# Embedding, attention over 16-token sequences, and a routed mixture-of-experts layer

A Trainium2 kernel in raw Bass, and a series of changes to it. Each change is traced through the code, then its result is given.

The kernel takes 2048 tokens in four chunks of 512 through embedding, attention and eighteen experts, two shared and sixteen routed. PE, ACT, DVE and Pool each walk the same list of steps and meet through semaphores whose counts follow chunks, half chunks, experts or weight blocks, while SP issues the loads. Chunk 0 goes first, as two halves interleaved by `alone()`, and during it ACT (`split_high`) and Pool (`split_low`) split the eighteen expert weight blocks into a high and a low part; the steps of later chunks run in the gaps of the expert loop. The blocks arrive through four slots in `stage_a` and `stage_b`, and `load_expert` refills a slot once `fw_h_done` and `fw_l_done` count both splits of the block in it. `stage_b` lies on the bytes of `hl`, which Pool writes in the expert loop.

## The inputs

The reference program's inputs, by name, type and shape:

~~~text
x: float32 [128, 256, 8]
L0_tok_conv_w: float32 [8, 64, 16]
L0_tok_emb_w: float32 [256, 512]
L0_tok_emb_b: float32 [256]
L0_attn_Wq: float32 [256, 256]
L0_attn_bq: float32 [256]
L0_attn_Wl: float32 [256, 64]
L0_attn_bl: float32 [64]
L0_attn_Wk: float32 [64, 256]
L0_attn_bk: float32 [256]
L0_attn_Wv: float32 [64, 256]
L0_attn_bv: float32 [256]
L0_attn_Wo: float32 [256, 256]
L0_attn_bo: float32 [256]
L0_ffn_router_weight: float32 [16, 256]
L0_ffn_e_bias: float32 [16]
L0_ffn_gate_w: float32 [16, 128, 256]
L0_ffn_up_w: float32 [16, 128, 256]
L0_ffn_down_w: float32 [16, 256, 128]
L0_ffn_sh_gate_w: float32 [256, 256]
L0_ffn_sh_up_w: float32 [256, 256]
L0_ffn_sh_down_w: float32 [256, 256]
~~~

## The kernel

This version passes the check below. Parts that the changes do not touch are left out, as marked.

~~~python
from contextlib import ExitStack
from typing import NamedTuple
import concourse.bass as bass
from concourse import mybir
F32 = mybir.dt.float32
F32R = mybir.dt.float32r
ALU = mybir.AluOpType
ACT = mybir.ActivationFunctionType
AX_X = mybir.AxisListType.X
P = 128
TOK = 2048
SEQ = 16
D = 256
KD = D // P
CH = 512
NCH = TOK // CH
BT = 512 // D
NT = CH // P
Q = 32
NQ = P // Q
NB = 2 * NQ * NT * 2
NE = 16
NSH = 2
NU = NE + NSH
NBUF = 3
LAG = 2
RING = 4
NGRP, TOPG, TOPK = 4, 2, 4
EPG = NE // NGRP
SCALE = 16 ** -0.5
ROUTE_SCALE = 2.5
EPS = 1e-5
C_BQ, C_BL, C_BK, C_BV, C_EVEN, C_ODD, NCOL = 0, 2, 3, 5, 7, 8, 9
W_Q, W_L, W_K, W_V, W_O, W_R, W_END = 0, 512, 768, 1024, 1280, 1792, 1824
ROUTE_OPS = 21
ROUTE_STEP = 22
ROUTE_AT = (0, 1, 14)
BIG = 3.4028234e38
ALONE = [0, 1, 2, 3, 4, 5, 6, 7, 7.5, 8, 9, 10, 11, 11.5, 12, 13, 14, 15, 15.5, 16, 16.5, 17, 18, 19, 20, 21]
OWN_FIRST = {22: 0, 23: 0, 24: 1, 25: 4}
OWN = {24: 1, 25: 3}
NEXT = {0: 5, 1: 6, 2: 8, 3: 9, 4: 11, 5: 12, 6: 13, 7: 15, 7.5: 16, 8: 17, 9: 18, 10: 19, 11: 20, 11.5: 18, 12: 20,
        13: 21, 14: 22, 15: 23, 15.5: 22, 16: 24, 16.5: 25, 17: 26, 18: 28, 19: 29, 20: 31, 21: 33, 22: 34, 23: 35}
SPLIT_HIGH = {3: 3, 5: 2, 8: 3, 10: 2, 13: 1, 16: 2, 17: 1, 18: 2, 20: 2}
SPLIT_LOW = {3: 3, 5: 2, 10: 2, 11.5: 3, 16: 4, 18: 2, 20: 2}
class Part(NamedTuple):
    c: int
    v: int
    t0: int
    nt: int
    first: bool = False
def whole(c):
    return Part(c, c + 1, 0, NT)
HALVES = [Part(0, h, h * BT, BT, True) for h in range(2)]
def alone():
    for i in range(len(ALONE) + 1):
        for h in range(2):
            if 0 <= i - h < len(ALONE):
                yield ALONE[i - h], HALVES[h]
def splits(table, s, x):
    if x.t0:
        return range(0)
    before = sum(n for at, n in table.items() if at < s)
    return range(before, before + table.get(s, 0))
def gap_steps(u, side, own, following, first=False):
    g = 2 * u + side
    return [(n, own) for n, at in (OWN_FIRST if first else OWN).items() if at == g] + \
           [(n, following) for n, at in NEXT.items() if at == g and following is not None]
def tower(nc, x_t, tok_w, attn_w, ffn_w, cols, rows, tri, ident, out_t, comb_d):
    at = {"end": (nc.sbuf_base + 63) // 64 * 64}
    def sb(name, shape, dt=F32, over=None):
        size = 4
        for n in shape[1:]:
            size *= n
        start = at[over] if over else at["end"]
        at[name] = start
        if not over:
            at["end"] += (size + 31) // 32 * 32
        assert start + size <= nc.sbuf_usable_end, (name, start, size)
        return nc.alloc_sbuf_tensor_at(name, shape, dt, offset=start)
    with ExitStack() as ctx:
        def sem(name):
            return ctx.enter_context(nc.semaphore(name))
        def pair(name):
            return sem(name + "0"), sem(name + "1")
        def psum(name, shape):
            return ctx.enter_context(nc.psum_tensor(name, shape, F32))
        ffn_h = sb("ffn_h", [P, NU, 3 * D], F32R)
        ffn_l = sb("ffn_l", [P, NU, 3 * D], F32R)
        aw_h = sb("aw_h", [P, W_R], F32R)
        aw_l = sb("aw_l", [P, W_R], F32R)
        rw_hl = sb("rw_hl", [P, KD, P], F32R)
        w_tok = sb("w_tok", [P, D])
        ident_s = sb("ident_s", [P, P])
        col = sb("col", [P, NCOL])
        bq_s = sb("bq_s", [P, KD])
# ... lines 97 to 134 left out
        hl = sb("hl", [P, NBUF, CH], F32R)
        aw_s = sb("aw_s", [P, W_END], over="h_s")
        at["stage_a"], at["stage_b"] = at["xn2"] + 2 * KD * CH * 4, at["hl"]
        stages = [sb(name, [P, 2, 3 * D], over=name) for name in ("stage_a", "stage_b")]
# ... lines 139 to 142 left out
        def pair_of_banks(m, x):
            if x.first:
                return ((pre, po), (pu, pg))[m][x.t0 // BT]
            return pre
        def bank(name, x):
            first = {"lat": (0, 0), "q0": (0, 1), "q1": (1, 0), "k0": (1, 1), "k1": (0, 0)}
            m, b = (first if x.first else {"lat": (0, 0), "q0": (0, 1), "q1": (0, 0), "k0": (0, 1), "k1": (0, 0)})[name]
            return pair_of_banks(m, x)[:, b, 0:x.nt * P]
        def token_major(x, b=0):
            return pair_of_banks(0, x)[:, :, :].rearrange("p b (t d) -> p (b t) d", d=D)[:, b * BT:b * BT + x.nt, :]
        def blocks(m, x):
            banks = pair_of_banks(1 - m, x)
            return banks[:, :, :].rearrange("p b (n j) -> p (b n) j", j=Q)[:, 0::NT // x.nt, :]
        def block_of(m, x):
            return m * NB // 2 + x.t0 * 2 * NQ
        def these(m, x):
            return slice(block_of(m, x), block_of(m, x) + x.nt * 2 * NQ)
        tok_in, small_in, aw_in, x_in = sem("tok_in"), sem("small_in"), sem("aw_in"), sem("x_in")
        ffn_in = [sem(f"ffn_in{i}") for i in range(RING)]
        consts, wtok_mm, wtok_done = sem("consts"), sem("wtok_mm"), sem("wtok_done")
        aw_h_done, aw_l_done, rw_done = sem("aw_h_done"), sem("aw_l_done"), sem("rw_done")
        fw_h_done, fw_l_done = sem("fw_h_done"), sem("fw_l_done")
        h0_mm, h0_sum, h0_done, h0_bo = sem("h0_mm"), sem("h0_sum"), sem("h0_done"), sem("h0_bo")
        ln_bn, ln_mv, ln_var, ln_rs, ln_xn = (pair(x) for x in ("ln_bn", "ln_mv", "ln_var", "ln_rs", "ln_xn"))
# ... lines 167 to 188 left out
        def par(c):
            return c % 2
        def bc(ap, n):
            return ap.unsqueeze(len(ap.shape)).to_broadcast([*ap.shape, n])
        def stage(u):
            return stages[u % RING // 2][:, u % 2, :]
        def value(eng, n):
            return n if isinstance(n, int) else eng.snap(n)
        def grouped(ap, nt):
            return ap.rearrange("p (b t n) -> p b t n", b=NQ, t=nt)
        def by_group(ap, nt):
            return ap.rearrange("p (t b n) -> p b t n", b=NQ, t=nt)
        @block.sync
        def _(sp):
            def load_expert(u):
                if u >= RING:
                    sp.wait_ge(fw_h_done, u - RING + 1)
                    sp.wait_ge(fw_l_done, u - RING + 1)
                sp.dma_start(stage(u), ffn_w[u]).then_inc(ffn_in[u % RING], 16)
            def load_x(c):
                sp.wait_ge(h0_mm, 2 * c)
                sp.dma_start(x_s[:, :], x_t[:, bass.ds(c * CH, CH)]).then_inc(x_in, 16)
            def store(c):
                sp.wait_ge(out_sb, c + 1)
                sp.dma_start(out_t[:, :, bass.ds(c * CH, CH)], out_s[:, :, :]).then_inc(stored, 16)
            def spread_weights(c, first=False, ahead=True):
                sp.wait_ge(comb_done, c + 1)
                sp.dma_start(comb_d, comb_t[:, :]).then_inc(comb_stored, 16)
                sp.wait_ge(comb_stored, 16 * (c + 1))
                for e in range(NE):
                    if e >= 2 or not first:
                        sp.wait_ge(weighted, c * NU + (NSH + e - 1 if e >= 2 else e - 1))
                    sp.dma_start(wts[:, e % 2, :], comb_d[e:e + 1, :].to_broadcast([P, CH])).then_inc(wts_in[e % 2], 16)
                    if e == 2 and not first:
                        store(c - 1)
                    if e == 4 and ahead:
                        load_x(c + 2)
# ... lines 226 to 230 left out
            sp.dma_start(tri_s[:, :], tri).then_inc(small_in, 16)
            sp.dma_start(aw_s[:, :], attn_w).then_inc(aw_in, 16)
            load_x(1)
            for u in range(NU):
# ... lines 235 to 243 left out
        def _(pe):
            def split_mm(out, w_at, x_at):
                i, n = 0, 3 * KD
                for k in range(KD):
                    for a, b in ((0, 0), (0, 1), (1, 0)):
                        last = pe.matmul(out, w_at(a, k), x_at(b, k), start=i == 0, stop=i == n - 1)
                        i += 1
                return last
            def transpose_xn(i, x):
                for k in range(KD):
                    for t in range(x.nt):
                        last = pe.transpose(pair_of_banks(0, x)[:, k, t * P:(t + 1) * P], xn[:, x.t0 + t, k * P:(k + 1) * P], ident_s[:, :])
                    last.then_inc(xn_tr[i], 1)
            def project(out, w0, stride, cols):
                return split_mm(out, lambda a, k: (aw_h, aw_l)[a][:, w0 + k * stride:w0 + k * stride + P],
                                lambda b, k: xnt[:, b, k, cols])
            def k_half(m, out, cols):
                for i, w in enumerate((aw_h, aw_l)):
                    last = pe.matmul(out, w[:, W_K + m * P:W_K + m * P + P], s1[:, cols], start=i == 0, stop=i == 1)
                last.then_inc(k_mm[m], 1)
            def prefix(s, x):
# ... lines 265 to 282 left out
                if s == 5:
                    if not first:
                        pe.wait_ge(lat_f, v + 1)
                    project(bank("q1", x), W_Q + P, D, cols).then_inc(q_mm[1], 1)
                    pe.wait_ge(lat_l, v + 1)
                    if not first:
                        pe.wait_ge(q_done[0], v + 1)
                    k_half(0, bank("k0", x), cols)
                if s == 6:
                    if not first:
                        pe.wait_ge(q_done[1], v + 1)
                    k_half(1, bank("k1", x), cols)
                if s == 7:
                    if not first:
                        for m in range(KD):
                            pe.wait_ge(k_even[m], v + 1)
                    else:
                        pe.wait_ge(q_done[0], v + 1)
                    for t in range(nt):
                        for i, w in enumerate((aw_h, aw_l)):
                            last = pe.matmul(token_major(x, int(first))[:, t, :], s1[:, (t0 + t) * P:(t0 + t + 1) * P], w[:, W_V:W_V + D],
                                             start=i == 0, stop=i == 1)
                    last.then_inc(v_mm, 1)
                if s in (7.5, 8, 11.5, 12):
# ... lines 307 to 311 left out
                    elif first:
                        pe.wait_ge(k_even[0] if m == 0 else v_done, n)
                    else:
                        pe.wait_ge(v_done if m == 0 else sc_done[0], n)
                    out = blocks(m, x).rearrange("p (g t h) j -> p g t h j", g=NQ, t=nt)
                    if s in (8, 12):
                        pe.wait_ge(sc_row[m], n)
                    for t in range(nt):
                        for b in range(NQ):
                            tok = slice((t0 + t) * P + b * Q, (t0 + t) * P + b * Q + Q)
                            for g in (1, 3) if s in (8, 12) else (0, 2):
                                rows_g = slice(g * Q, g * Q + Q)
                                last = pe.matmul(out[b * Q:b * Q + Q, g, t], q_t[rows_g, m, tok], keo[rows_g, m, :, tok],
                                                 start=True, stop=True, tile_position=(g * Q, b * Q))
                    last.then_inc((sc_mm if s in (8, 12) else sc_row)[m], 1)
                if s in (15.5, 16, 16.5, 17):
                    m = int(s > 16)
                    n = value(pe, v + 1)
                    pe.wait_ge(tok_in, 16)
                    pe.wait_ge(pt_done[m], n)
                    if not first and s in (15.5, 16.5):
                        pe.wait_ge(sc_done[1] if m == 0 else o_done[0], n)
                    out = blocks(m, x).rearrange("p (g t h) j -> p g t h j", g=NQ, t=nt)
                    if s in (16, 17):
                        pe.wait_ge(pv_row[m], n)
                    for t in range(nt):
                        for g in range(NQ):
                            blk = block_of(m, x) + (g * nt + t) * 2
                            for b in (1, 3) if s in (16, 17) else (0, 2):
                                rows_b = slice(b * Q, b * Q + Q)
                                last = pe.matmul(out[g * Q:g * Q + Q, b, t], v_s[rows_b, t0 + t, m * P + g * Q:m * P + g * Q + Q],
                                                 pt[rows_b, blk:blk + 2, :], start=True, stop=True, tile_position=(b * Q, g * Q))
                    last.then_inc((pv_mm if s in (16, 17) else pv_row)[m], 1)
                if s == 18:
                    for m in range(KD):
                        pe.wait_ge(o_hi[m], v + 1)
                        pe.wait_ge(o_lo[m], v + 1)
                    for t in range(nt):
                        last = split_mm(token_major(x)[:, t, :], lambda a, m: oht[:, m, a, (t0 + t) * P:(t0 + t + 1) * P],
                                        lambda b, m: (aw_h, aw_l)[b][:, W_O + m * D:W_O + m * D + D])
                        if t % BT == BT - 1:
                            last.then_inc(wo_mm, 1)
# ... lines 354 to 380 left out
            def residual(c, first):
                if not first:
                    pe.wait_ge(po_free, c)
                pe.wait_ge(h1_done, c + 2)
                for k in range(KD):
                    for t in range(NT):
                        last = pe.matmul(po[:, k, t * P:(t + 1) * P], hres[:, t, k * P:(k + 1) * P], ident_s[:, :],
                                         is_transpose=True, start=t == 0, stop=False, skip_group_check=True)
                last.then_inc(res_mm, 1)
            def ffn_mm(c, u, out, off):
                return split_mm(out, lambda a, k: (ffn_h, ffn_l)[a][:, u, off + k * P:off + k * P + P],
                                lambda b, k: xn2[:, par(c), b, k, :])
            def expert(c, u, following, first=False):
                if first:
                    pe.wait_ge(fw_l_done, u + 1)
                if u > 1 or not first:
                    pe.wait_ge(silu, c * NU + u - 1)
                ffn_mm(c, u, pg[:, u % 2, :], 0).then_inc(g_mm, 1)
                for n, cn in gap_steps(u, 0, c, following, first):
                    prefix(n, whole(cn))
                if u > 1 or not first:
                    pe.wait_ge(gated, c * NU + u - 1)
                ffn_mm(c, u, pu[:, u % 2, :], D).then_inc(u_mm, 1)
                if u == LAG:
                    residual(c, first)
                if u >= LAG:
                    down_mm(c * NU + u - LAG, u - LAG)
                elif not first:
                    down_mm(c * NU + u - LAG, NU + u - LAG)
                for n, cn in gap_steps(u, 1, c, following, first):
                    prefix(n, whole(cn))
            def down_mm(n, u):
                pe.wait_ge(h_lo, n + 1)
                for k in range(KD):
                    for i, (w, x) in enumerate(((ffn_h, hh), (ffn_h, hl), (ffn_l, hh))):
                        last = pe.matmul(po[:, k, :], w[:, u, 2 * D + k * P:2 * D + k * P + P], x[:, u % NBUF, :],
                                         start=False, stop=u == NU - 1 and i == 2, skip_group_check=True)
                last.then_inc(down, 1)
            pe.wait_ge(tok_in, 16)
            for i in range(4):
                last = pe.matmul(pre[i * Q:i * Q + Q, 0, 0:D], emb_s[:, 4 * D + i * Q:4 * D + i * Q + Q], emb_s[:, i * D:i * D + D],
                                 start=True, stop=True)
            last.then_inc(wtok_mm, 1)
            pe.wait_ge(wtok_done, 1)
            pe.wait_ge(small_in, 64)
            for s, x in alone():
                if s == 4:
                    pe.wait_ge(aw_h_done, 1)
                    pe.wait_ge(aw_l_done, 1)
                prefix(s, x)
            for u in range(NU):
                expert(0, u, 1, first=True)
            with pe.Fori(1, NCH - 1) as c:
                for u in range(NU):
                    expert(c, u, c + 1)
            for u in range(NU):
                expert(NCH - 1, u, None)
            for u in range(NU - LAG, NU):
                down_mm((NCH - 1) * NU + u, u)
        @block.scalar
        def _(act):
            def prefix(s, x, early=False):
                c, v, t0, nt, first = x
                cols, tiles = slice(t0 * P, (t0 + nt) * P), slice(t0, t0 + nt)
                if s in (3, 20):
                    i = int(s == 20)
                    if early and i == 1:
                        act.wait_ge(fw_l_done, NU)
                    dst = xnt[:, 0, :, cols] if i == 0 else xn2[:, par(c), 0, :, cols]
                    for k in range(KD):
                        act.wait_ge(xn_tr[i], KD * v + k + 1)
                        act.activation(dst[:, k, :], pair_of_banks(0, x)[:, k, 0:nt * P], ACT.Copy).then_inc(xn_hi[i], 1)
                if s == 4:
                    act.wait_ge(lat_f, v + 1)
                    act.activation(s1[:, cols], tmp[:, cols], ACT.Copy).then_inc(lat_h, 1)
                    if not (first or early):
                        act.wait_ge(stored, 16 * (c - 1))
                if s in (4, 5):
                    m = s - 4
                    act.wait_ge(q_mm[m], v + 1)
                    act.activation(q_t[:, m, cols], bank(f"q{m}", x), ACT.Identity, bias=bq_s[:, m:m + 1], scale=SCALE).then_inc(q_done[m], 1)
                if s in (5, 6):
                    m = s - 5
                    act.wait_ge(k_odd[m], v + 1)
                    act.activation(keo[:, m, 0, cols], bank(f"k{m}", x), ACT.Identity, bias=bk_e[:, m:m + 1], scale=even).then_inc(k_even[m], 1)
                if s == 7:
                    act.wait_ge(v_mm, v + 1)
                    act.activation(v_s[:, tiles, :], token_major(x, int(first)), ACT.Copy).then_inc(v_done, 1)
                if s in (8, 12):
                    m = int(s == 12)
                    act.wait_ge(sc_mm[m], v + 1)
                    if m == 1:
                        act.wait_ge(sc_done[0], v + 1)
                    act.activation(tmp[:, cols].rearrange("p (n j) -> p n j", j=SEQ), blocks(m, x)[:, :, 0:SEQ], ACT.Identity, bias=0.0, scale=even)\
                       .then_inc(sc_t[m], 1)
                if s in (9, 13):
                    m = int(s == 13)
                    act.wait_ge(sm_sub[m], v + 1)
                    act.activation(sd[:, these(m, x), :], sd[:, these(m, x), :], ACT.Exp).then_inc(sm_exp[m], 1)
                if s in (16, 17):
                    m = s - 16
                    act.wait_ge(pv_mm[m], v + 1)
                    if m == 1:
                        act.wait_ge(o_lo[0], v + 1)
                    act.activation(tmp[:, cols].rearrange("p (n j) -> p n j", j=Q), blocks(m, x)[:, 1::2, :], ACT.Identity,
                                   bias=col[:, C_BV + m:C_BV + m + 1], scale=odd).then_inc(pv_t[m], 1)
                    act.wait_ge(o_done[m], v + 1)
                    act.activation(by_group(oht[:, m, 0, cols], nt), grouped(of[:, m, cols], nt), ACT.Copy).then_inc(o_hi[m], 1)
                if s == 21:
                    act.wait_ge(lg_mm, v + 1)
                    act.activation(tmp[0:2 * NE, cols], pair_of_banks(0, x)[0:2 * NE, 0, 0:nt * P], ACT.Copy).then_inc(lg_sb, 1)
                if s == 22:
                    act.wait_ge(lg_tr, c + 1)
                    act.activation(rt[:, 0:2, :].rearrange("p a n -> p (a n)"), pre[:, 1, 0:NT * 2 * NE], ACT.Copy).then_inc(lg_tok, 1)
                    act.wait_ge(route, ROUTE_OPS * c + 1)
                    act.activation(rt[:, 3, :], rt[:, 2, :], ACT.Exp, scale=-1.0).then_inc(lg_exp, 1)
                if s == 25:
                    act.wait_ge(comb_tr, c + 1)
                    act.activation(comb_t[:, :], pre[0:NE, 0, :], ACT.Copy).then_inc(comb_done, 1)
            def finish(c, last=False):
                act.wait_ge(down, NU * (c + 1))
                if last:
                    act.wait_ge(stored, 16 * (NCH - 1))
                act.activation(out_s[:, :, :], po[:, :, :], ACT.Copy).then_inc(out_sb, 1)
                act.wait_ge(out_sb, c + 1)
                act.sem_inc(po_free, 1)
            def expert(c, u, following, first=False):
                if u == LAG and not first:
                    finish(c - 1)
                act.wait_ge(g_mm, c * NU + u + 1)
                if u > 0 or not first:
                    act.wait_ge(gated, c * NU + u)
                act.activation(sg[:, :], pg[:, u % 2, :], ACT.Silu).then_inc(silu, 1)
                for n, cn in gap_steps(u, 0, c, following, first):
                    prefix(n, whole(cn), early=first)
                act.wait_ge(weighted, c * NU + u + 1)
                if u >= NBUF or not first:
                    act.wait_ge(down, c * NU + u - NBUF + 1)
                act.activation(hh[:, u % NBUF, :], h_s[:, u % NBUF, :], ACT.Copy).then_inc(h_hi, 1)
                for n, cn in gap_steps(u, 1, c, following, first):
                    prefix(n, whole(cn), early=first)
            def split_high(u):
                act.wait_ge(ffn_in[u % RING], 16 * (u // RING + 1))
                act.activation(ffn_h[:, u, :], stage(u), ACT.Copy).then_inc(fw_h_done, 1)
            act.wait_ge(wtok_mm, 1)
            act.activation(w_tok[:, :], pre[:, 0, 0:D], ACT.Copy).then_inc(wtok_done, 1)
            act.wait_ge(aw_in, 16)
            act.activation(aw_h[:, :], aw_s[:, 0:W_R], ACT.Copy).then_inc(aw_h_done, 1)
            for s, x in alone():
                for u in splits(SPLIT_HIGH, s, x):
                    split_high(u)
                prefix(s, x)
# ... lines 533 to 541 left out
        def _(dve):
            def norm_stats(i, x):
                for t in range(x.t0, x.t0 + x.nt):
                    last = dve.bn_stats(bn[:, t, :], hres[:, t, :])
                last.then_inc(ln_bn[i], 1)
                n = value(dve, x.v + 1)
                dve.wait_ge(small_in, 64)
                dve.wait_ge(ln_bn[i], n)
                for t in range(x.t0, x.t0 + x.nt):
                    last = dve.bn_aggr(mv[:, t, :], bn[:, t, :])
                last.then_inc(ln_mv[i], 1)
            def norm_apply(i, x):
                dve.wait_ge(ln_rs[i], x.v + 1)
                for t in range(x.t0, x.t0 + x.nt):
                    last = dve.tensor_scalar(xn[:, t, :], hres[:, t, :], mv[:, t, 0:1], rstd[:, 2, t:t + 1], ALU.subtract, ALU.mult)
                last.then_inc(ln_xn[i], 1)
            def prefix(s, x):
                c, v, t0, nt, first = x
                cols, tiles = slice(t0 * P, (t0 + nt) * P), slice(t0, t0 + nt)
                if s == 0:
                    if not first:
                        dve.wait_ge(res_mm, c)
                    for b in range(nt // BT):
                        tiles, there = slice(t0 + b * BT, t0 + b * BT + BT), slice(b * BT, b * BT + BT)
                        dve.wait_ge(h0_mm, 2 * c + t0 // BT + b + 1)
                        dve.tensor_tensor(hres[:, tiles, :], token_major(x)[:, there, :], row[:, 0:D].unsqueeze(1).to_broadcast([P, BT, D]), ALU.add)\
                           .then_inc(h0_sum, 1)
                    for b in range(nt // BT):
                        tiles = slice(t0 + b * BT, t0 + b * BT + BT)
                        dve.wait_ge(h0_sum, 2 * c + t0 // BT + b + 1)
                        last = dve.tensor_scalar(hres[:, tiles, :], hres[:, tiles, :], 0.0, None, ALU.max)
                    last.then_inc(h0_done, 1)
# ... lines 574 to 578 left out
                if s in (3, 20):
                    i = int(s == 20)
                    hi, lo = (xnt[:, j, :, cols] if i == 0 else xn2[:, par(c), j, :, cols] for j in range(2))
                    for k in range(KD):
                        dve.wait_ge(xn_hi[i], KD * v + k + 1)
                        dve.tensor_tensor(lo[:, k, :], pair_of_banks(0, x)[:, k, 0:nt * P], hi[:, k, :].bitcast(F32), ALU.subtract).then_inc(xn_lo[i], 1)
                if s == 4:
                    dve.wait_ge(lat_mm, v + 1)
                    if not first:
                        dve.wait_ge(comb_stored, 16 * c)
                    dve.tensor_scalar(tmp[:, cols], bank("lat", x), col[:, C_BL:C_BL + 1], None, ALU.add).then_inc(lat_f, 1)
                    dve.wait_ge(lat_h, v + 1)
                    dve.tensor_tensor(s1[64:128, cols], tmp[64:128, cols], s1[64:128, cols].bitcast(F32), ALU.subtract).then_inc(lat_l, 1)
                if s in (5, 6):
                    m = s - 5
# ... lines 594 to 600 left out
                if s in (9, 13):
# ... lines 602 to 605 left out
                    dve.wait_ge(sm_max[m], v + 1)
                    dve.tensor_tensor(sd[:, half, :], sd[:, half, :], bc(mx[:, half], SEQ), ALU.subtract).then_inc(sm_sub[m], 1)
                if s in (10, 14):
                    m = int(s == 14)
# ... lines 610 to 625 left out
                if s in (16, 17):
# ... lines 627 to 631 left out
                    dve.tensor_tensor(by_group(oht[:, m, 1, cols], nt), grouped(of[:, m, cols], nt), by_group(oht[:, m, 0, cols], nt).bitcast(F32),
                                      ALU.subtract).then_inc(o_lo[m], 1)
                if s == 18:
                    dve.wait_ge(h0_bo, v + 1)
                    for b in range(nt // BT):
                        tiles, there = slice(t0 + b * BT, t0 + b * BT + BT), slice(b * BT, b * BT + BT)
                        dve.wait_ge(wo_mm, 2 * c + t0 // BT + b + 1)
                        last = dve.tensor_tensor(hres[:, tiles, :], token_major(x)[:, there, :], hres[:, tiles, :], ALU.add)
                    last.then_inc(h1_done, 1)
                    dve.wait_ge(h1_done, v + 1)
                    norm_stats(1, x)
                if s == 19:
                    norm_apply(1, x)
                if s in range(ROUTE_STEP, ROUTE_STEP + 3):
                    routing(s, c)
            def routing(s, c):
                done = [ROUTE_OPS * c + ROUTE_AT[s - ROUTE_STEP]]
                def step(ins):
                    done[0] = done[0] + 1
                    ins.then_inc(route, 1)
                    dve.wait_ge(route, done[0])
                score, sc, w = rt[:, 3, :], rt[:, 2, :], rt[:, 2, :]
                def by_tile(ap):
                    return ap.rearrange("p (t e) -> p t e", t=NT)
# ... lines 656 to 692 left out
                    dve.wait_ge(small_in, 64)
                    dve.wait_ge(top_done, c + 1)
                    for t in range(NT):
                        last = dve.match_replace(found[:, t, :], top[:, t, :], masked[:, t, :], BIG)
                    step(last)
                    step(dve.scalar_tensor_tensor(by_tile(w), found[:, :, 0:NE], BIG, by_tile(score), ALU.is_ge, ALU.mult))
                    tot = rg[:, 0, 0:NT]
                    step(dve.tensor_reduce(tot, by_tile(w), AX_X, ALU.add))
                    step(dve.tensor_scalar(tot, tot, 1e-20, None, ALU.add))
                    step(dve.reciprocal(tot, tot))
                    step(dve.scalar_tensor_tensor(comb[:, :, 0:NE], by_tile(w), ROUTE_SCALE, bc(tot, NE), ALU.mult, ALU.mult))
            def expert(c, u, following, first=False):
                for n, cn in gap_steps(u, 0, c, following, first):
                    prefix(n, whole(cn))
                dve.wait_ge(silu, c * NU + u + 1)
                dve.wait_ge(u_mm, c * NU + u + 1)
                if u >= NBUF or not first:
                    dve.wait_ge(h_lo, c * NU + u - NBUF + 1)
                dve.tensor_tensor(h_s[:, u % NBUF, :], sg[:, :], pu[:, u % 2, :], ALU.mult).then_inc(gated, 1)
                dve.wait_ge(gated, c * NU + u + 1)
                if u < NSH:
                    dve.sem_inc(weighted, 1)
                else:
                    dve.wait_ge(wts_in[u % 2], c * (NE * 8) + (u - NSH) // 2 * 16 + 16)
                    dve.tensor_tensor(h_s[:, u % NBUF, :], h_s[:, u % NBUF, :], wts[:, u % 2, :], ALU.mult).then_inc(weighted, 1)
                for n, cn in gap_steps(u, 1, c, following, first):
                    prefix(n, whole(cn))
            dve.memset(rstd[:, 3, :], EPS)
            dve.memset(masked[:, :, NE:NE + 8], -BIG)
            dve.memset(comb[:, :, NE:Q], 0.0)
            dve.memset(rstd[:, 1, :], -0.5).then_inc(consts, 1)
            dve.memset(rw_hl[:, :, :].bitcast(F32), 0.0).then_inc(consts, 1)
            dve.wait_ge(small_in, 64)
            dve.tensor_scalar(bq_s[:, :], col[:, C_BQ:C_BQ + KD], SCALE, None, ALU.mult)
            dve.tensor_scalar(bk_e[:, :], col[:, C_BK:C_BK + KD], even, None, ALU.mult).then_inc(consts, 1)
            for s, x in alone():
                if s == 3 and not x.t0:
                    dve.wait_ge(aw_h_done, 1)
                    dve.tensor_tensor(aw_l[:, :], aw_s[:, 0:W_R], aw_h[:, :].bitcast(F32), ALU.subtract).then_inc(aw_l_done, 1)
                if s == 7 and not x.t0:
                    r = aw_s[:, W_R:W_END].rearrange("p (k e) -> p k e", k=KD)
                    dve.wait_ge(consts, 3)
                    dve.tensor_copy(rw_hl[:, :, 0:NE], r).then_inc(consts, 1)
                    dve.wait_ge(consts, 4)
                    dve.tensor_tensor(rw_hl[:, :, NE:2 * NE], r, rw_hl[:, :, 0:NE].bitcast(F32), ALU.subtract).then_inc(rw_done, 1)
                prefix(s, x)
            for u in range(NU):
                expert(0, u, 1, first=True)
            with dve.Fori(1, NCH - 1) as c:
                for u in range(NU):
                    expert(c, u, c + 1)
            for u in range(NU):
                expert(NCH - 1, u, None)
        @block.gpsimd
        def _(pool):
            def rsqrt(i, v, tiles):
                pool.wait_ge(ln_mv[i], v + 1)
                pool.tensor_tensor(rstd[:, 0, tiles], mv[:, tiles, 1], rstd[:, 3, tiles], ALU.add).then_inc(ln_var[i], 1)
                pool.wait_ge(ln_var[i], v + 1)
                pool.tensor_tensor(rstd[:, 2, tiles], rstd[:, 0, tiles], rstd[:, 1, tiles], ALU.pow).then_inc(ln_rs[i], 1)
            def prefix(s, x):
                c, v, t0, nt, first = x
                cols, tiles = slice(t0 * P, (t0 + nt) * P), slice(t0, t0 + nt)
                if s == 1:
                    rsqrt(0, v, tiles)
                if s == 3:
                    pool.wait_ge(ln_xn[0], v + 1)
                    pool.tensor_tensor(hres[:, tiles, :], hres[:, tiles, :], row[:, D:2 * D].unsqueeze(1).to_broadcast([P, nt, D]), ALU.add)\
                        .then_inc(h0_bo, 1)
                if s in (10, 14):
                    m = int(s == 14)
                    half = these(m, x)
                    pool.wait_ge(sm_r01[m], v + 1)
                    pool.tensor_tensor(p32[:, half, SEQ:Q], sd[:, half, :], bc(rc[:, 2, half], SEQ), ALU.mult).then_inc(p_odd[m], 1)
                if s == 18:
                    rsqrt(1, v, tiles)
            def expert(c, u, following, first=False):
                for n, cn in gap_steps(u, 0, c, following, first):
                    prefix(n, whole(cn))
                pool.wait_ge(h_hi, c * NU + u + 1)
                if u >= NBUF or not first:
                    pool.wait_ge(down, c * NU + u - NBUF + 1)
                pool.tensor_tensor(hl[:, u % NBUF, :], h_s[:, u % NBUF, :], hh[:, u % NBUF, :].bitcast(F32), ALU.subtract).then_inc(h_lo, 1)
                for n, cn in gap_steps(u, 1, c, following, first):
                    prefix(n, whole(cn))
            def split_low(u):
                pool.wait_ge(fw_h_done, u + 1)
                pool.tensor_tensor(ffn_l[:, u, :], stage(u), ffn_h[:, u, :].bitcast(F32), ALU.subtract).then_inc(fw_l_done, 1)
            pool.wait_ge(consts, 1)
            pool.wait_ge(small_in, 64)
            for s, x in alone():
                for u in splits(SPLIT_LOW, s, x):
                    split_low(u)
                prefix(s, x)
            for u in range(NU):
                expert(0, u, 1, first=True)
            with pool.Fori(1, NCH - 1) as c:
                for u in range(NU):
                    expert(c, u, c + 1)
            for u in range(NU):
                expert(NCH - 1, u, None)
def kernel(**inputs):
    import numpy as np
    import concourse.bacc as bacc
    from concourse.bass_utils import run_bass_kernel_spmd
    g = {k: np.asarray(v) for k, v in inputs.items()}
    C, F, PER = g["L0_tok_conv_w"].shape
    x = g["x"].reshape(TOK, PER, C).transpose(2, 1, 0).reshape(P, TOK)
    emb = g["L0_tok_emb_w"].T.reshape(C // 2, P, D).transpose(1, 0, 2).reshape(P, -1)
    conv = np.zeros((P, C // 2, 2, PER), np.float32)
    for ch in range(C):
        conv[(ch % 2) * F:(ch % 2) * F + F, ch // 2, ch % 2] = g["L0_tok_conv_w"][ch]
    tok = np.concatenate([emb, conv.reshape(P, -1)], 1)
    def halves(w):
        return w.reshape(KD, P, -1).transpose(1, 0, 2).reshape(P, -1)
    twice = lambda a, axis: np.concatenate([a, a], axis)
    attn = np.concatenate([halves(g["L0_attn_Wq"]), halves(twice(g["L0_attn_Wl"], 1)), twice(g["L0_attn_Wk"], 0),
                           twice(g["L0_attn_Wv"], 0), halves(g["L0_attn_Wo"]), halves(g["L0_ffn_router_weight"].T)], 1)
    experts = []
    for e in range(NSH):
        s = slice(e * P, e * P + P)
        experts.append((g["L0_ffn_sh_gate_w"][s], g["L0_ffn_sh_up_w"][s], g["L0_ffn_sh_down_w"][:, s]))
    for e in range(NE):
        experts.append((g["L0_ffn_gate_w"][e], g["L0_ffn_up_w"][e], g["L0_ffn_down_w"][e]))
    ffn = np.stack([np.concatenate([halves(a.T), halves(b.T), d.T], 1) for a, b, d in experts])
    half = (np.arange(P) // SEQ) % 2
    cols = np.concatenate([g["L0_attn_bq"].reshape(KD, P).T, twice(g["L0_attn_bl"], 0)[:, None], g["L0_attn_bk"].reshape(KD, P).T,
                           g["L0_attn_bv"].reshape(KD, P).T, (half == 0)[:, None], (half == 1)[:, None]], 1)
    rows = np.concatenate([g["L0_tok_emb_b"], g["L0_attn_bo"], g["L0_ffn_e_bias"]])
    tri = np.tril(np.ones((NGRP, NGRP)), -1).ravel()
    arrays = {"x_t": x, "tok_w": tok, "attn_w": attn, "ffn_w": ffn, "cols": cols, "rows": np.broadcast_to(rows, (P, rows.size)),
# ... lines 824 to 826 left out
    args = [nc.dram_tensor(n, a.shape, F32, kind="ExternalInput").ap() for n, a in arrays.items()]
    out = nc.dram_tensor("out_t", (D, TOK), F32, kind="ExternalOutput").ap()
    comb_d = nc.dram_tensor("comb_d", (NE, CH), F32, kind="Internal").ap()
# ... lines 830 to 833 left out
~~~

## The check

Each version is built for the chip and then run in the instruction-level simulator with its race detector on. The run must end, and the outputs must be finite and agree with the reference within bounds. A version can fail by a data race (a PSUM bank conflict among them), a semaphore race, a deadlock, NaN or inf, wrong values, a read of memory that it has not written, or a refusal by the build. The simulator fills memory that was never written with NaN and refuses most reads of bytes that still belong to an earlier tile.

## Change 1, to the kernel above

~~~diff
--- before.py
+++ after.py
@@ -37,7 +37,7 @@
 ROUTE_AT = (0, 1, 14)
 BIG = 3.4028234e38
 ALONE = [0, 1, 2, 3, 4, 5, 6, 7, 7.5, 8, 9, 10, 11, 11.5, 12, 13, 14, 15, 15.5, 16, 16.5, 17, 18, 19, 20, 21]
-OWN_FIRST = {22: 0, 23: 0, 24: 1, 25: 4}
+OWN_FIRST = {23: 0, 24: 1, 25: 4}
 OWN = {24: 1, 25: 3}
 NEXT = {0: 5, 1: 6, 2: 8, 3: 9, 4: 11, 5: 12, 6: 13, 7: 15, 7.5: 16, 8: 17, 9: 18, 10: 19, 11: 20, 11.5: 18, 12: 20,
         13: 21, 14: 22, 15: 23, 15.5: 22, 16: 24, 16.5: 25, 17: 26, 18: 28, 19: 29, 20: 31, 21: 33, 22: 34, 23: 35}
@@ -54,9 +54,10 @@
 HALVES = [Part(0, h, h * BT, BT, True) for h in range(2)]
 def alone():
     for i in range(len(ALONE) + 1):
-        for h in range(2):
+        for h in (1, 0):
             if 0 <= i - h < len(ALONE):
                 yield ALONE[i - h], HALVES[h]
+    yield ROUTE_STEP, whole(0)
 def splits(table, s, x):
     if x.t0:
         return range(0)
@@ -726,9 +727,10 @@
             dve.tensor_scalar(bq_s[:, :], col[:, C_BQ:C_BQ + KD], SCALE, None, ALU.mult)
             dve.tensor_scalar(bk_e[:, :], col[:, C_BK:C_BK + KD], even, None, ALU.mult).then_inc(consts, 1)
             for s, x in alone():
-                if s == 3 and not x.t0:
+                if s in (3, 4) and not x.t0:
                     dve.wait_ge(aw_h_done, 1)
-                    dve.tensor_tensor(aw_l[:, :], aw_s[:, 0:W_R], aw_h[:, :].bitcast(F32), ALU.subtract).then_inc(aw_l_done, 1)
+                    w = slice(0, W_K) if s == 3 else slice(W_K, W_R)
+                    dve.tensor_tensor(aw_l[:, w], aw_s[:, w], aw_h[:, w].bitcast(F32), ALU.subtract).then_inc(aw_l_done, 1)
                 if s == 7 and not x.t0:
                     r = aw_s[:, W_R:W_END].rearrange("p (k e) -> p k e", k=KD)
                     dve.wait_ge(consts, 3)
@@ -784,6 +786,7 @@
                 for u in splits(SPLIT_LOW, s, x):
                     split_low(u)
                 prefix(s, x)
+            pool.wait_ge(fw_l_done, NU)
             for u in range(NU):
                 expert(0, u, 1, first=True)
             with pool.Fori(1, NCH - 1) as c:
~~~

The change visits the second half first in `alone()`, moves step 22 of chunk 0 out of `OWN_FIRST` to its end, writes `aw_l` in two pieces, and adds a pool wait on `fw_l_done`. Two things are to be checked: whether `k_half` reads `aw_l` only after its second piece is written, and whether under the new half order every engine's waits are met by work that can already run.

`k_half` reads `aw_l` from column `W_K`, 768, upward, which is the second piece. Ahead of it PE runs `pe.wait_ge(lat_l, v + 1)`. DVE raises `lat_l` with its last operation of step 4, and the second piece is written in front of step 4 of the first half, with the `lat_f` operation between. The Trainium skill, "PSUM — Partial Sum Buffer", states that VectorE's queue is strict FIFO, so `lat_l` 1 covers the piece.

Pass `i` now yields `ALONE[i - 1]` of the second half, then `ALONE[i]` of the first. Every step still runs count 1 before count 2, on all engines alike, and step 22 runs once. `split_high(u)` needs `split_low(u - 4)`: blocks 8 and 9 at step 10 need low 4 of step 5 and low 5, Pool's first work at step 10. Pool waits ahead in `split_low(13)` at step 16 for ACT's step 17; its next own work is step 18's `rsqrt`, which step 19 uses, so ACT gets there. Blocks 14 to 17 need low 10 to 13, all of step 16. The added wait counts Pool's own 18 raises.

Verdict: it passes the check.

Result: the version passed the check.

## Change 2, on top of change 1

This one passes the check and is taken as given; some later changes start from it.

~~~diff
--- before.py
+++ after.py
@@ -41,8 +41,8 @@
 OWN = {24: 1, 25: 3}
 NEXT = {0: 5, 1: 6, 2: 8, 3: 9, 4: 11, 5: 12, 6: 13, 7: 15, 7.5: 16, 8: 17, 9: 18, 10: 19, 11: 20, 11.5: 18, 12: 20,
         13: 21, 14: 22, 15: 23, 15.5: 22, 16: 24, 16.5: 25, 17: 26, 18: 28, 19: 29, 20: 31, 21: 33, 22: 34, 23: 35}
-SPLIT_HIGH = {3: 3, 5: 2, 8: 3, 10: 2, 13: 1, 16: 2, 17: 1, 18: 2, 20: 2}
-SPLIT_LOW = {3: 3, 5: 2, 10: 2, 11.5: 3, 16: 4, 18: 2, 20: 2}
+SPLIT_HIGH = {4: 2, 5: 2, 8: 2, 9: 1, 10: 2, 13: 1, 16: 1, 17: 2, 18: 2, 20: 3}
+SPLIT_LOW = {4: 2, 5: 3, 10: 2, 11.5: 3, 16: 3, 20: 5}
 class Part(NamedTuple):
     c: int
     v: int
@@ -425,9 +425,9 @@
             pe.wait_ge(wtok_done, 1)
             pe.wait_ge(small_in, 64)
             for s, x in alone():
-                if s == 4:
+                if s in (4, 5):
                     pe.wait_ge(aw_h_done, 1)
-                    pe.wait_ge(aw_l_done, 1)
+                    pe.wait_ge(aw_l_done, s - 3)
                 prefix(s, x)
             for u in range(NU):
                 expert(0, u, 1, first=True)
~~~

## Change 3, to the kernel above

~~~diff
--- before.py
+++ after.py
@@ -37,12 +37,12 @@
 ROUTE_AT = (0, 1, 14)
 BIG = 3.4028234e38
 ALONE = [0, 1, 2, 3, 4, 5, 6, 7, 7.5, 8, 9, 10, 11, 11.5, 12, 13, 14, 15, 15.5, 16, 16.5, 17, 18, 19, 20, 21]
-OWN_FIRST = {22: 0, 23: 0, 24: 1, 25: 4}
+OWN_FIRST = {23: 0, 24: 1, 25: 4}
 OWN = {24: 1, 25: 3}
 NEXT = {0: 5, 1: 6, 2: 8, 3: 9, 4: 11, 5: 12, 6: 13, 7: 15, 7.5: 16, 8: 17, 9: 18, 10: 19, 11: 20, 11.5: 18, 12: 20,
         13: 21, 14: 22, 15: 23, 15.5: 22, 16: 24, 16.5: 25, 17: 26, 18: 28, 19: 29, 20: 31, 21: 33, 22: 34, 23: 35}
-SPLIT_HIGH = {3: 3, 5: 2, 8: 3, 10: 2, 13: 1, 16: 2, 17: 1, 18: 2, 20: 2}
-SPLIT_LOW = {3: 3, 5: 2, 10: 2, 11.5: 3, 16: 4, 18: 2, 20: 2}
+SPLIT_HIGH = {4: 2, 5: 2, 8: 3, 10: 2, 13: 1, 16: 2, 17: 1, 18: 2, 20: 3}
+SPLIT_LOW = {4: 2, 5: 3, 10: 2, 11.5: 3, 16: 3, 19: 1, 20: 4}
 class Part(NamedTuple):
     c: int
     v: int
@@ -57,6 +57,7 @@
         for h in range(2):
             if 0 <= i - h < len(ALONE):
                 yield ALONE[i - h], HALVES[h]
+    yield ROUTE_STEP, whole(0)
 def splits(table, s, x):
     if x.t0:
         return range(0)
@@ -784,6 +785,7 @@
                 for u in splits(SPLIT_LOW, s, x):
                     split_low(u)
                 prefix(s, x)
+            pool.wait_ge(fw_l_done, NU)
             for u in range(NU):
                 expert(0, u, 1, first=True)
             with pool.Fori(1, NCH - 1) as c:
~~~

The change moves step 22 of chunk 0 from `OWN_FIRST` to the end of `alone()`, redistributes the weight splits over the steps, and adds a pool wait for `fw_l_done` to reach `NU`. Two things are to be checked: whether `split_high`, `split_low` and the `stage` reloads can always advance without a cycle of waits, and whether all reads of `stage_b` finish before `hl` is first written.

Splits stand in front of a first-half step, and the preceding step of the second half follows. Pool waits ahead of ACT for block 4 (step 5, ACT's step 8), block 9 (11.5, ACT's 13) and block 12 (16, ACT's 17); its own work at steps 10, 14 and 18 falls outside those spans. ACT's `split_high(u)` needs `split_low(u - 4)`. Blocks 7 and 8 at step 10 need low 3 and 4 of step 5, so ACT gets past them to the second half's step 9, on which Pool's second-half step 10 depends. Blocks 9 to 12 need low 5 to 8 of steps 10 and 11.5, and 13 and 14 need low 9 and 10. Blocks 15 to 17 at step 20 need low 11 to 13 of steps 16 and 19. Low 14 to 17 come at step 20. No cycle forms.

`stage_b` starts at `at["hl"]` and serves blocks with `u % RING` 2 or 3, last 14 and 15. `pool.wait_ge(fw_l_done, NU)` asks for all 18 raises before the expert loop writes `hl`, and each `split_low` had waited for ACT's read through `fw_h_done`.

Verdict: it passes the check.

Result: the version passed the check.

## Change 4, on top of change 1

~~~diff
--- before.py
+++ after.py
@@ -41,8 +41,8 @@
 OWN = {24: 1, 25: 3}
 NEXT = {0: 5, 1: 6, 2: 8, 3: 9, 4: 11, 5: 12, 6: 13, 7: 15, 7.5: 16, 8: 17, 9: 18, 10: 19, 11: 20, 11.5: 18, 12: 20,
         13: 21, 14: 22, 15: 23, 15.5: 22, 16: 24, 16.5: 25, 17: 26, 18: 28, 19: 29, 20: 31, 21: 33, 22: 34, 23: 35}
-SPLIT_HIGH = {3: 3, 5: 2, 8: 3, 10: 2, 13: 1, 16: 2, 17: 1, 18: 2, 20: 2}
-SPLIT_LOW = {3: 3, 5: 2, 10: 2, 11.5: 3, 16: 4, 18: 2, 20: 2}
+SPLIT_HIGH = {4: 2, 5: 2, 8: 3, 10: 2, 13: 1, 16: 2, 17: 1, 18: 1, 20: 2, 21: 2}
+SPLIT_LOW = {4: 2, 5: 2, 11.5: 5, 16: 4, 20: 3, 21: 2}
 class Part(NamedTuple):
     c: int
     v: int
@@ -54,7 +54,7 @@
 HALVES = [Part(0, h, h * BT, BT, True) for h in range(2)]
 def alone():
     for i in range(len(ALONE) + 1):
-        for h in (1, 0):
+        for h in range(2):
             if 0 <= i - h < len(ALONE):
                 yield ALONE[i - h], HALVES[h]
     yield ROUTE_STEP, whole(0)
~~~

The change redistributes the `split_high` and `split_low` calls over the steps and returns `alone()` to visiting the first half before the second. Two things are to be checked: whether pool can reach `split_low(4)` at step 11.5 without needing ACT work queued behind `split_high(8)` at step 10, and whether all reads of `stage_b` finish before `hl` is first written.

Steps 4 and 5 give Pool blocks 0 to 3, so `split_low(4)` opens step 11.5. With `range(2)` a first-half step is followed by the preceding step of the second half, and Pool therefore has the second half's step 10 ahead of step 11.5. There `pool.wait_ge(sm_r01[m], v + 1)` asks for 2, and the product reads the second half of `sd`, which ACT's `ACT.Exp` of step 9 writes. ACT queues that second-half Exp behind step 10 of the first half and the splits in front of it, blocks 7 and 8.

The circle closes. `split_high(8)` waits for `ffn_in[0]` at 48. `load_expert(8)` on SP waits for `fw_l_done` 5. The count is 4, and the fifth raise is `split_low(4)`. Pool cannot reach it until `sm_r01[0]` is 2, which stands for the second-half Exp and `sm_exp[0]` 2. That Exp is queued behind `split_high(8)`.

As for `stage_b`, the wait `pool.wait_ge(fw_l_done, NU)` of the version it starts from would order its reads before `hl`, but Pool never arrives there.

Verdict: it deadlocks.

Result: the version deadlocked.

~~~text
DeadlockException: Deadlock detected!
simulate(): machine quiescent with 59 timeline(s) still parked — deadlock:
  core 0 I-129: parked on SemWait { wait: SyncWait { sync_type: semaphore, id: 115, ant_name: Some("fw_l_done"), wait_mode: sem_ge_imm, wait_value: Some(5), wait_reg: None }, receive_overhead_ns: 0 }
  core 0 I-2879: parked on SemWait { wait: SyncWait { sync_type: semaphore, id: 104, ant_name: Some("ffn_in0"), wait_mode: sem_ge_imm, wait_value: Some(48), wait_reg: None }, receive_overhead_ns: 8 }
  core 0 I-2881: parked on DeviceAcquire { device: Engine { engine: Activation, component: WAIT_STAGE }, role: OTHER, parts: DeviceParts { mask: 65535, mode: 0 } }
  core 0 I-2883: parked on DeviceAcquire { device: Engine { engine: Activation, component: WAIT_STAGE }, role: OTHER, parts: DeviceParts { mask: 65535, mode: 0 } }
[cut]
~~~

## Change 5, on top of change 3

~~~diff
--- before.py
+++ after.py
@@ -41,8 +41,8 @@
 OWN = {24: 1, 25: 3}
 NEXT = {0: 5, 1: 6, 2: 8, 3: 9, 4: 11, 5: 12, 6: 13, 7: 15, 7.5: 16, 8: 17, 9: 18, 10: 19, 11: 20, 11.5: 18, 12: 20,
         13: 21, 14: 22, 15: 23, 15.5: 22, 16: 24, 16.5: 25, 17: 26, 18: 28, 19: 29, 20: 31, 21: 33, 22: 34, 23: 35}
-SPLIT_HIGH = {4: 2, 5: 2, 8: 3, 10: 2, 13: 1, 16: 2, 17: 1, 18: 2, 20: 3}
-SPLIT_LOW = {4: 2, 5: 3, 10: 2, 11.5: 3, 16: 3, 19: 1, 20: 4}
+SPLIT_HIGH = {4: 2, 5: 2, 8: 3, 10: 2, 14: 2, 17: 2, 18: 2, 20: 2, 21: 1}
+SPLIT_LOW = {4: 2, 5: 3, 8: 2, 11.5: 3, 16: 3, 20: 3, 21: 2}
 class Part(NamedTuple):
     c: int
     v: int
~~~

The change redistributes the `split_high` and `split_low` calls over the steps, placing some of each at step 21. Two things are to be checked: whether ACT can reach `split_high(9)` at step 14 while pool waits for it in `split_low(9)` at step 11.5, and whether every `stage` slot is released by `split_low` in time for the `split_high` call that needs its reload.

ACT's splits in front of step 14 are blocks 9 and 10. Ahead of them stand step 13 of the first half and step 12 of the second. Pool, waiting in `split_low(9)` at step 11.5, has finished step 10 of both halves; queued behind is step 14, whose product reads the `sd` that step 13's Exp writes, so step 13 comes before it. `split_high(9)` also needs `fw_l_done` 6, which is `split_low(5)` at Pool's step 8, met by ACT's step 8. ACT arrives and Pool goes on.

For the slots, `split_high(u)` needs `split_low(u - 4)`. Blocks 4 to 6 need low 0 to 2 of steps 4 and 5; 7 and 8 need low 3 and 4 of step 5, the latter met by ACT's step 8. Block 10 needs low 6 of step 8, 11 and 12 low 7 and 8, 13 and 14 low 9 and 10. Blocks 15 and 16 at step 20 need low 11 and 12, met by ACT's step 17. Block 17 at step 21 needs low 13 of Pool's step 20, with only step 18's `rsqrt` between it and step 16's splits. Every refill is released in time.

Verdict: it passes the check.

Result: the version passed the check.

## Change 6, on top of change 2

~~~diff
--- before.py
+++ after.py
@@ -41,8 +41,8 @@
 OWN = {24: 1, 25: 3}
 NEXT = {0: 5, 1: 6, 2: 8, 3: 9, 4: 11, 5: 12, 6: 13, 7: 15, 7.5: 16, 8: 17, 9: 18, 10: 19, 11: 20, 11.5: 18, 12: 20,
         13: 21, 14: 22, 15: 23, 15.5: 22, 16: 24, 16.5: 25, 17: 26, 18: 28, 19: 29, 20: 31, 21: 33, 22: 34, 23: 35}
-SPLIT_HIGH = {4: 2, 5: 2, 8: 2, 9: 1, 10: 2, 13: 1, 16: 1, 17: 2, 18: 2, 20: 3}
-SPLIT_LOW = {4: 2, 5: 3, 10: 2, 11.5: 3, 16: 3, 20: 5}
+SPLIT_HIGH = {5: 4, 8: 3, 10: 2, 13: 1, 16: 2, 17: 1, 18: 2, 20: 3}
+SPLIT_LOW = {5: 5, 10: 2, 11.5: 3, 16: 4, 20: 4}
 class Part(NamedTuple):
     c: int
     v: int
~~~

The change redistributes the weight splits, starting both `split_high` and `split_low` at step 5 and placing the last four `split_low` calls at step 20. Two things are to be checked: whether ACT can reach `split_high(13)` at step 18 while pool waits for it in `split_low(13)` at step 16, and whether the reads of `stage_b` finish before pool first writes `hl`.

`split_high(13)` stands in front of step 18 of the first half, behind step 17 of both halves. Those steps wait for `pv_mm`, `o_lo` and `o_done`. Pool in `split_low(13)` at step 16 has finished step 14 of both halves; behind it lies `rsqrt` of step 18, and `ln_rs[1]` serves `norm_apply` in step 19. ACT's step 17 comes before all of that. The slot of block 13 needs `split_low(9)` of step 11.5, which waits for ACT's step 13, past by then. Elsewhere `split_low(4)` at step 5 waits for ACT's step 8 with no Pool work before step 10, block 14 needs low 10, and blocks 15 to 17 at step 20 need low 11 to 13 of step 16. ACT arrives.

`stage_b` starts at `at["hl"]`, and blocks 14 and 15 are its last users, split at step 20 with raises 15 and 16 of `fw_l_done`. The version it starts from has `pool.wait_ge(fw_l_done, NU)` in front of the expert loop, where Pool first writes `hl`. Count 18 includes both raises, and each `split_low` had waited for ACT's read of its slot.

Verdict: it passes the check.

Result: the version passed the check.

## Change 7, on top of change 2

~~~diff
--- before.py
+++ after.py
@@ -41,8 +41,8 @@
 OWN = {24: 1, 25: 3}
 NEXT = {0: 5, 1: 6, 2: 8, 3: 9, 4: 11, 5: 12, 6: 13, 7: 15, 7.5: 16, 8: 17, 9: 18, 10: 19, 11: 20, 11.5: 18, 12: 20,
         13: 21, 14: 22, 15: 23, 15.5: 22, 16: 24, 16.5: 25, 17: 26, 18: 28, 19: 29, 20: 31, 21: 33, 22: 34, 23: 35}
-SPLIT_HIGH = {4: 2, 5: 2, 8: 2, 9: 1, 10: 2, 13: 1, 16: 1, 17: 2, 18: 2, 20: 3}
-SPLIT_LOW = {4: 2, 5: 3, 10: 2, 11.5: 3, 16: 3, 20: 5}
+SPLIT_HIGH = {5: 4, 8: 3, 10: 2, 13: 1, 16: 2, 17: 1, 18: 2, 20: 3}
+SPLIT_LOW = {5: 5, 10: 2, 11.5: 3, 16: 4, 20: 4}
 class Part(NamedTuple):
     c: int
     v: int
@@ -786,7 +786,6 @@
                 for u in splits(SPLIT_LOW, s, x):
                     split_low(u)
                 prefix(s, x)
-            pool.wait_ge(fw_l_done, NU)
             for u in range(NU):
                 expert(0, u, 1, first=True)
             with pool.Fori(1, NCH - 1) as c:
~~~

The change redistributes the `split_high` and `split_low` calls, starting both at step 5, and removes the pool engine's wait for `fw_l_done` to reach `NU` before its expert loop. Two things are to be checked: whether the `stage_b` reads of `split_low(14)` and `split_low(15)` are ordered before the first writes of `hl`, and whether ACT can reach `split_high(13)` while pool waits in `split_low(13)`.

`stage_b` starts at `at["hl"]`. `stage(14)` is its first slot, 3072 bytes, and `hl[:, 0, :]` covers the first 2048 of them. `split_low(14)` stands at step 20, and Pool's last work ahead of it is `rsqrt` of step 18. The first write of `hl` waits for `h_hi` 1, which leads back through `weighted` and `u_mm` to PE's `pe.wait_ge(fw_l_done, u + 1)`, asking for 1. SP's `load_expert(17)` asks for 14, which is `split_low(13)`, and step 19 takes `ln_rs[1]`. All of these precede `split_low(14)`, whose raise is the fifteenth, so its read has no completion ordered before the write. Block 15 stands the same way to `hl[:, 1, :]`.

The second place holds: ACT's step 17 needs Pool's step 14, finished before step 16, while the next work queued behind `split_low(13)` is step 18's `rsqrt`.

The Trainium skill, "GPSIMD Engine Reference", says a core keeps its 16 partitions and starts an instruction after its share of the last, so silicon would keep these bytes; the check's ordering rule is what breaks.

Verdict: it fails with a data race.

Result: the version failed with a data race.

~~~text
RaceCondition: Single-core race (core 0)
WRITE(hl_95) without proper synchronization with prior op READ(stage_b_98) which is Pool instruction #34, but this WRITE is only synchronized with Pool instructions through #33.
Prior Instruction I-4627 :  PL TensorTensor wait:S[fw_h_done]>=15 out=[dt.float32r@ffn_l_50_set+10752:[[13824, 128], [1, 768]]] in=[dt.float32@stage_b_98_set:[[1536, 128], [1, 768]], dt.float32@ffn_h_49_set+10752:[[13824, 128], [1, 768]]] op=AluOpType.subtract  update:S[fw_l_done]++1
Current Instruction I-4635 :  PL TensorTensor wait:S[h_hi]>=1 out=[dt.float32r@hl_95_set:[[1536, 128], [1, 512]]] in=[dt.float32@h_s_93_set:[[1536, 128], [1, 512]], dt.float32@hh_94_set:[[1536, 128], [1, 512]]] op=AluOpType.subtract  update:S[h_lo]++1
~~~

## Change 8, on top of change 3

~~~diff
--- before.py
+++ after.py
@@ -42,7 +42,7 @@
 NEXT = {0: 5, 1: 6, 2: 8, 3: 9, 4: 11, 5: 12, 6: 13, 7: 15, 7.5: 16, 8: 17, 9: 18, 10: 19, 11: 20, 11.5: 18, 12: 20,
         13: 21, 14: 22, 15: 23, 15.5: 22, 16: 24, 16.5: 25, 17: 26, 18: 28, 19: 29, 20: 31, 21: 33, 22: 34, 23: 35}
 SPLIT_HIGH = {4: 2, 5: 2, 8: 3, 10: 2, 13: 1, 16: 2, 17: 1, 18: 2, 20: 3}
-SPLIT_LOW = {4: 2, 5: 3, 10: 2, 11.5: 3, 16: 3, 19: 1, 20: 4}
+SPLIT_LOW = {4: 2, 5: 3, 10: 2, 11.5: 3, 16: 4, 20: 4}
 class Part(NamedTuple):
     c: int
     v: int
@@ -785,7 +785,6 @@
                 for u in splits(SPLIT_LOW, s, x):
                     split_low(u)
                 prefix(s, x)
-            pool.wait_ge(fw_l_done, NU)
             for u in range(NU):
                 expert(0, u, 1, first=True)
             with pool.Fori(1, NCH - 1) as c:
~~~

The change moves one `split_low` call from step 19 to step 16 and removes the pool engine's wait for `fw_l_done` to reach `NU` before its expert loop. Two things are to be checked: whether the `stage_b` reads of `split_low(14)` and `split_low(15)` are ordered before the first writes of `hl`, and whether ACT can reach `split_high(13)` at step 18 while pool waits in `split_low(13)`.

Pool takes blocks 10 to 13 at step 16 and blocks 14 to 17 at step 20. Its last own work, `rsqrt` for the second half's step 18, comes in the pass of step 19, ahead of `split_low(14)`. That call reads `stage(14)`, the first 3072 bytes of `stage_b`, and `stage_b` begins at `at["hl"]`. With the wait gone, the next Pool write to those bytes is `hl[:, 0, :]`, held by `pool.wait_ge(h_hi, c * NU + u + 1)` at 1. Behind `h_hi` 1 stand `weighted`, `u_mm`, PE's `fw_l_done` 1, the reload of block 17 with `fw_l_done` 14, and `ln_rs[1]`. The newest Pool work among them is that `rsqrt`. `split_low(14)` makes raise 15, so its read is not ordered before the write: a race, and block 15 meets `hl[:, 1, :]` likewise.

ACT does reach `split_high(13)`: step 17 of the first half needs nothing from Pool's step 18, and step 14 is done before step 16.

Each Pool core works through its own 16 partitions instruction by instruction, so a chip would not lose these bytes; the check's rule is broken.

Verdict: it fails with a data race.

Result: the version failed with a data race.

~~~text
RaceCondition: Single-core race (core 0)
WRITE(hl_95) without proper synchronization with prior op READ(stage_b_98) which is Pool instruction #34, but this WRITE is only synchronized with Pool instructions through #33.
Prior Instruction I-4621 :  PL TensorTensor wait:S[fw_h_done]>=15 out=[dt.float32r@ffn_l_50_set+10752:[[13824, 128], [1, 768]]] in=[dt.float32@stage_b_98_set:[[1536, 128], [1, 768]], dt.float32@ffn_h_49_set+10752:[[13824, 128], [1, 768]]] op=AluOpType.subtract  update:S[fw_l_done]++1
Current Instruction I-4629 :  PL TensorTensor wait:S[h_hi]>=1 out=[dt.float32r@hl_95_set:[[1536, 128], [1, 512]]] in=[dt.float32@h_s_93_set:[[1536, 128], [1, 512]], dt.float32@hh_94_set:[[1536, 128], [1, 512]]] op=AluOpType.subtract  update:S[h_lo]++1
~~~

## Change 9, to the kernel above

~~~diff
--- before.py
+++ after.py
@@ -726,9 +726,10 @@
             dve.tensor_scalar(bq_s[:, :], col[:, C_BQ:C_BQ + KD], SCALE, None, ALU.mult)
             dve.tensor_scalar(bk_e[:, :], col[:, C_BK:C_BK + KD], even, None, ALU.mult).then_inc(consts, 1)
             for s, x in alone():
-                if s == 3 and not x.t0:
+                if s in (3, 4) and not x.t0:
                     dve.wait_ge(aw_h_done, 1)
-                    dve.tensor_tensor(aw_l[:, :], aw_s[:, 0:W_R], aw_h[:, :].bitcast(F32), ALU.subtract).then_inc(aw_l_done, 1)
+                    w = slice(0, W_K) if s == 3 else slice(W_K, W_R)
+                    dve.tensor_tensor(aw_l[:, w], aw_s[:, w], aw_h[:, w].bitcast(F32), ALU.subtract).then_inc(aw_l_done, 1)
                 if s == 7 and not x.t0:
                     r = aw_s[:, W_R:W_END].rearrange("p (k e) -> p k e", k=KD)
                     dve.wait_ge(consts, 3)
~~~

The change has DVE write `aw_l` in two pieces, the columns below `W_K` at step 3 and the rest at step 4, raising `aw_l_done` after each. Two things are to be checked: whether `k_half` reads `aw_l` only after the second piece is written, given the PE's waits, and whether step 4 on the PE reads only `aw_l` columns below `W_K`.

DVE writes columns 0 to 767 of `aw_l` in front of step 3 and columns 768 to 1791 in front of step 4, both for the first half. `k_half` takes `w[:, W_K + m * P:W_K + m * P + P]`, which starts at 768. In step 5 PE runs `pe.wait_ge(lat_l, v + 1)` ahead of `k_half`, for both halves and without a condition on `first`. `lat_l` 1 comes from the second DVE operation of step 4, behind the second piece and the `lat_f` operation. VectorE's queue is strict FIFO, so `lat_l` 1 means that the piece is written. Steps 7 and 18, which read from `W_V` and `W_O`, follow on the same PE queue.

Step 4 hands out `lat` and `q0`: DVE adds the bias to `bank("lat", x)` and ACT scales the bank of `q0`. Their weights lie in `attn_w` at `W_L`, 512 to 767, and `W_Q`, 0 to 511, both below `W_K`, 768. The first raise of `aw_l_done` follows the write of exactly those columns, and `pe.wait_ge(aw_l_done, 1)` before step 4 asks for that raise.

Verdict: it passes the check.

Result: the version passed the check.

## Change 10, on top of change 9

~~~diff
--- before.py
+++ after.py
@@ -41,8 +41,8 @@
 OWN = {24: 1, 25: 3}
 NEXT = {0: 5, 1: 6, 2: 8, 3: 9, 4: 11, 5: 12, 6: 13, 7: 15, 7.5: 16, 8: 17, 9: 18, 10: 19, 11: 20, 11.5: 18, 12: 20,
         13: 21, 14: 22, 15: 23, 15.5: 22, 16: 24, 16.5: 25, 17: 26, 18: 28, 19: 29, 20: 31, 21: 33, 22: 34, 23: 35}
-SPLIT_HIGH = {3: 3, 5: 2, 8: 3, 10: 2, 13: 1, 16: 2, 17: 1, 18: 2, 20: 2}
-SPLIT_LOW = {3: 3, 5: 2, 10: 2, 11.5: 3, 16: 4, 18: 2, 20: 2}
+SPLIT_HIGH = {4: 2, 5: 2, 8: 2, 9: 1, 10: 2, 13: 1, 16: 1, 17: 2, 18: 2, 20: 3}
+SPLIT_LOW = {4: 2, 5: 3, 10: 2, 11.5: 3, 16: 3, 20: 5}
 class Part(NamedTuple):
     c: int
     v: int
~~~

The change redistributes the `split_high` and `split_low` calls over the steps, with the last five `split_low` calls at step 20. Two things are to be checked: whether the `stage_b` reads of `split_low(14)` and `split_low(15)` are ordered before the first writes of `hl`, and whether ACT can reach `split_high(9)` at step 13 while pool waits for it in `split_low(9)` at step 11.5.

`stages` places `stage_b` at `at["hl"]`, so `hl[:, 0, :]` and `stage(14)` share their first 2048 bytes. Blocks 13 to 17 now all fall to Pool at step 20, behind step 18's `rsqrt`, Pool's last own work before the expert loop. The first write of `hl` waits for `h_hi` 1. That count rests on ACT, whose queue passed `split_high(17)`; its load, on SP, waits for `fw_l_done` 14, which is `split_low(13)`. PE asks for only 1 at `u` 0. `split_low(14)` makes raise 15, beyond everything the chain has waited for, so its read of `stage_b` and the write of `hl` have no semaphore between them. That is the race. Block 15 lies the same way under `hl[:, 1, :]`.

The second place holds. `split_high(9)` at step 13 needs low 5 of Pool's step 10, and Pool, parked in `split_low(9)`, has step 14 as its next own work, which reads the Exp of step 13.

A Pool core finishes its share of one instruction on its own 16 partitions before the next, so silicon would not be harmed; the check's ordering rule is.

Verdict: it fails with a data race.

Result: the version failed with a data race.

~~~text
RaceCondition: Single-core race (core 0)
WRITE(hl_95) without proper synchronization with prior op READ(stage_b_98) which is Pool instruction #34, but this WRITE is only synchronized with Pool instructions through #33.
Prior Instruction I-4623 :  PL TensorTensor wait:S[fw_h_done]>=15 out=[dt.float32r@ffn_l_50_set+10752:[[13824, 128], [1, 768]]] in=[dt.float32@stage_b_98_set:[[1536, 128], [1, 768]], dt.float32@ffn_h_49_set+10752:[[13824, 128], [1, 768]]] op=AluOpType.subtract  update:S[fw_l_done]++1
Current Instruction I-4631 :  PL TensorTensor wait:S[h_hi]>=1 out=[dt.float32r@hl_95_set:[[1536, 128], [1, 512]]] in=[dt.float32@h_s_93_set:[[1536, 128], [1, 512]], dt.float32@hh_94_set:[[1536, 128], [1, 512]]] op=AluOpType.subtract  update:S[h_lo]++1
~~~
